# DLRM pair-interaction tower: last reduction and MLP moved into the next chunk, with PSUM banks regrouped as three product slots, one transpose bank and one reduction bank

A Trainium2 kernel in raw Bass, reviewed for correctness before it was run.

## The reference

~~~python
import numpy as np
import jax
import jax.numpy as jnp
def _softmax(x, axis=-1):
    return jax.nn.softmax(x, axis=axis)
def _gelu(x):
    return jax.nn.gelu(x, approximate=True)
def _silu(x):
    return jax.nn.silu(x)
def _sigmoid(x):
    return jax.nn.sigmoid(x)
def _layernorm(x, axis=-1, eps=1e-05):
    m = jnp.mean(x, axis=axis, keepdims=True)
    v = jnp.var(x, axis=axis, keepdims=True)
    return (x - m) / jnp.sqrt(v + eps)
def _scatter_add(tgt, idx, src, axis=0):
    return tgt.at[idx].add(src)
def _segment_sum(src, seg, n):
    return jax.ops.segment_sum(src, seg, n)
kernel_name = 'mk_dlrm_tower_d1_rec_r8_9814b5'
def setup_inputs(seed: int=0):
    np.random.seed(seed)
    _w = jnp.asarray
    def _rec_inputs():
        import jax
        import jax.numpy as jnp
        _tk = jax.random.key(seed)
        dense_ctx = jax.random.normal(jax.random.fold_in(_tk, 190), (2048, 16), jnp.float32)
        ids = jnp.stack([jax.random.randint(jax.random.fold_in(_tk, 200 + f), (2048,), 0, v, jnp.int32) for f, v in enumerate([12500, 1250, 1000, 12500, 125000, 125000, 1000, 125000, 1250, 1000, 12500, 1250, 125000, 12500, 1250, 1000, 12500, 12500, 125000, 12500, 125000, 1000, 1000, 1000, 12500, 12500, 12500, 1250, 1000, 1000, 1000, 12500, 1000, 1250, 12500, 1000, 1000, 1250, 1000, 12500])], axis=1)
        tbl_0 = 0.05 * jax.random.normal(jax.random.fold_in(_tk, 500 + 0), (12500, 32), jnp.float32)
        tbl_1 = 0.05 * jax.random.normal(jax.random.fold_in(_tk, 500 + 1), (1250, 32), jnp.float32)
        tbl_2 = 0.05 * jax.random.normal(jax.random.fold_in(_tk, 500 + 2), (1000, 32), jnp.float32)
        tbl_3 = 0.05 * jax.random.normal(jax.random.fold_in(_tk, 500 + 3), (12500, 32), jnp.float32)
        tbl_4 = 0.05 * jax.random.normal(jax.random.fold_in(_tk, 500 + 4), (125000, 32), jnp.float32)
        tbl_5 = 0.05 * jax.random.normal(jax.random.fold_in(_tk, 500 + 5), (125000, 32), jnp.float32)
        tbl_6 = 0.05 * jax.random.normal(jax.random.fold_in(_tk, 500 + 6), (1000, 32), jnp.float32)
        tbl_7 = 0.05 * jax.random.normal(jax.random.fold_in(_tk, 500 + 7), (125000, 32), jnp.float32)
        tbl_8 = 0.05 * jax.random.normal(jax.random.fold_in(_tk, 500 + 8), (1250, 32), jnp.float32)
        tbl_9 = 0.05 * jax.random.normal(jax.random.fold_in(_tk, 500 + 9), (1000, 32), jnp.float32)
        tbl_10 = 0.05 * jax.random.normal(jax.random.fold_in(_tk, 500 + 10), (12500, 32), jnp.float32)
        tbl_11 = 0.05 * jax.random.normal(jax.random.fold_in(_tk, 500 + 11), (1250, 32), jnp.float32)
        tbl_12 = 0.05 * jax.random.normal(jax.random.fold_in(_tk, 500 + 12), (125000, 32), jnp.float32)
        tbl_13 = 0.05 * jax.random.normal(jax.random.fold_in(_tk, 500 + 13), (12500, 32), jnp.float32)
        tbl_14 = 0.05 * jax.random.normal(jax.random.fold_in(_tk, 500 + 14), (1250, 32), jnp.float32)
        tbl_15 = 0.05 * jax.random.normal(jax.random.fold_in(_tk, 500 + 15), (1000, 32), jnp.float32)
        tbl_16 = 0.05 * jax.random.normal(jax.random.fold_in(_tk, 500 + 16), (12500, 32), jnp.float32)
        tbl_17 = 0.05 * jax.random.normal(jax.random.fold_in(_tk, 500 + 17), (12500, 32), jnp.float32)
        tbl_18 = 0.05 * jax.random.normal(jax.random.fold_in(_tk, 500 + 18), (125000, 32), jnp.float32)
        tbl_19 = 0.05 * jax.random.normal(jax.random.fold_in(_tk, 500 + 19), (12500, 32), jnp.float32)
        tbl_20 = 0.05 * jax.random.normal(jax.random.fold_in(_tk, 500 + 20), (125000, 32), jnp.float32)
        tbl_21 = 0.05 * jax.random.normal(jax.random.fold_in(_tk, 500 + 21), (1000, 32), jnp.float32)
        tbl_22 = 0.05 * jax.random.normal(jax.random.fold_in(_tk, 500 + 22), (1000, 32), jnp.float32)
        tbl_23 = 0.05 * jax.random.normal(jax.random.fold_in(_tk, 500 + 23), (1000, 32), jnp.float32)
        tbl_24 = 0.05 * jax.random.normal(jax.random.fold_in(_tk, 500 + 24), (12500, 32), jnp.float32)
        tbl_25 = 0.05 * jax.random.normal(jax.random.fold_in(_tk, 500 + 25), (12500, 32), jnp.float32)
        tbl_26 = 0.05 * jax.random.normal(jax.random.fold_in(_tk, 500 + 26), (12500, 32), jnp.float32)
        tbl_27 = 0.05 * jax.random.normal(jax.random.fold_in(_tk, 500 + 27), (1250, 32), jnp.float32)
        tbl_28 = 0.05 * jax.random.normal(jax.random.fold_in(_tk, 500 + 28), (1000, 32), jnp.float32)
        tbl_29 = 0.05 * jax.random.normal(jax.random.fold_in(_tk, 500 + 29), (1000, 32), jnp.float32)
        tbl_30 = 0.05 * jax.random.normal(jax.random.fold_in(_tk, 500 + 30), (1000, 32), jnp.float32)
        tbl_31 = 0.05 * jax.random.normal(jax.random.fold_in(_tk, 500 + 31), (12500, 32), jnp.float32)
        tbl_32 = 0.05 * jax.random.normal(jax.random.fold_in(_tk, 500 + 32), (1000, 32), jnp.float32)
        tbl_33 = 0.05 * jax.random.normal(jax.random.fold_in(_tk, 500 + 33), (1250, 32), jnp.float32)
        tbl_34 = 0.05 * jax.random.normal(jax.random.fold_in(_tk, 500 + 34), (12500, 32), jnp.float32)
        tbl_35 = 0.05 * jax.random.normal(jax.random.fold_in(_tk, 500 + 35), (1000, 32), jnp.float32)
        tbl_36 = 0.05 * jax.random.normal(jax.random.fold_in(_tk, 500 + 36), (1000, 32), jnp.float32)
        tbl_37 = 0.05 * jax.random.normal(jax.random.fold_in(_tk, 500 + 37), (1250, 32), jnp.float32)
        tbl_38 = 0.05 * jax.random.normal(jax.random.fold_in(_tk, 500 + 38), (1000, 32), jnp.float32)
        tbl_39 = 0.05 * jax.random.normal(jax.random.fold_in(_tk, 500 + 39), (12500, 32), jnp.float32)
        _rk = jax.random.fold_in(_tk, 7)
        W_top1 = 0.0354441 * jax.random.normal(jax.random.fold_in(_tk, 801), (796, 512), jnp.float32)
        W_top2 = 0.0441942 * jax.random.normal(jax.random.fold_in(_tk, 802), (512, 256), jnp.float32)
        W_top3 = 0.0625 * jax.random.normal(jax.random.fold_in(_tk, 803), (256, 1), jnp.float32)
        b_top1 = jnp.zeros((512,), jnp.float32)
        b_top2 = jnp.zeros((256,), jnp.float32)
        return (dense_ctx, ids, tbl_0, tbl_1, tbl_2, tbl_3, tbl_4, tbl_5, tbl_6, tbl_7, tbl_8, tbl_9, tbl_10, tbl_11, tbl_12, tbl_13, tbl_14, tbl_15, tbl_16, tbl_17, tbl_18, tbl_19, tbl_20, tbl_21, tbl_22, tbl_23, tbl_24, tbl_25, tbl_26, tbl_27, tbl_28, tbl_29, tbl_30, tbl_31, tbl_32, tbl_33, tbl_34, tbl_35, tbl_36, tbl_37, tbl_38, tbl_39, W_top1, b_top1, W_top2, b_top2, W_top3)
    dense_ctx, ids, tbl_0, tbl_1, tbl_2, tbl_3, tbl_4, tbl_5, tbl_6, tbl_7, tbl_8, tbl_9, tbl_10, tbl_11, tbl_12, tbl_13, tbl_14, tbl_15, tbl_16, tbl_17, tbl_18, tbl_19, tbl_20, tbl_21, tbl_22, tbl_23, tbl_24, tbl_25, tbl_26, tbl_27, tbl_28, tbl_29, tbl_30, tbl_31, tbl_32, tbl_33, tbl_34, tbl_35, tbl_36, tbl_37, tbl_38, tbl_39, W_top1, b_top1, W_top2, b_top2, W_top3 = _rec_inputs()
    def _L0_rec_setup():
        import jax, jax.numpy as jnp
        import numpy as np
        NUM_FIELDS = 40
        _I_IDX, _J_IDX = np.triu_indices(NUM_FIELDS, k=1)
        key = jax.random.key(seed)
        k1, k2 = jax.random.split(key)
        batch, num_fields, embed_dim = (1024, NUM_FIELDS, 32)
        num_interactions = num_fields * (num_fields - 1) // 2
        embeddings = jax.random.normal(k1, (batch, num_fields, embed_dim), dtype=jnp.float32)
        W = jax.random.normal(k2, (num_interactions, embed_dim, embed_dim), dtype=jnp.float32)
        return {'embeddings': embeddings, 'W': W}
    _L0_rec_all = _L0_rec_setup()
    _L0_rec_in = {k: v for k, v in _L0_rec_all.items() if k in ('W',)}
    del _L0_rec_all
    return {'dense_ctx': dense_ctx, 'ids': ids, 'tbl_0': tbl_0, 'tbl_1': tbl_1, 'tbl_2': tbl_2, 'tbl_3': tbl_3, 'tbl_4': tbl_4, 'tbl_5': tbl_5, 'tbl_6': tbl_6, 'tbl_7': tbl_7, 'tbl_8': tbl_8, 'tbl_9': tbl_9, 'tbl_10': tbl_10, 'tbl_11': tbl_11, 'tbl_12': tbl_12, 'tbl_13': tbl_13, 'tbl_14': tbl_14, 'tbl_15': tbl_15, 'tbl_16': tbl_16, 'tbl_17': tbl_17, 'tbl_18': tbl_18, 'tbl_19': tbl_19, 'tbl_20': tbl_20, 'tbl_21': tbl_21, 'tbl_22': tbl_22, 'tbl_23': tbl_23, 'tbl_24': tbl_24, 'tbl_25': tbl_25, 'tbl_26': tbl_26, 'tbl_27': tbl_27, 'tbl_28': tbl_28, 'tbl_29': tbl_29, 'tbl_30': tbl_30, 'tbl_31': tbl_31, 'tbl_32': tbl_32, 'tbl_33': tbl_33, 'tbl_34': tbl_34, 'tbl_35': tbl_35, 'tbl_36': tbl_36, 'tbl_37': tbl_37, 'tbl_38': tbl_38, 'tbl_39': tbl_39, 'W_top1': W_top1, 'b_top1': b_top1, 'W_top2': W_top2, 'b_top2': b_top2, 'W_top3': W_top3, 'L0_rec_W': _L0_rec_in['W']}
def reference(dense_ctx, ids, tbl_0, tbl_1, tbl_2, tbl_3, tbl_4, tbl_5, tbl_6, tbl_7, tbl_8, tbl_9, tbl_10, tbl_11, tbl_12, tbl_13, tbl_14, tbl_15, tbl_16, tbl_17, tbl_18, tbl_19, tbl_20, tbl_21, tbl_22, tbl_23, tbl_24, tbl_25, tbl_26, tbl_27, tbl_28, tbl_29, tbl_30, tbl_31, tbl_32, tbl_33, tbl_34, tbl_35, tbl_36, tbl_37, tbl_38, tbl_39, W_top1, b_top1, W_top2, b_top2, W_top3, L0_rec_W):
    import jax
    import jax.numpy as jnp
    def _L0_rec_ref(embeddings, W):
        import jax, jax.numpy as jnp
        import numpy as np
        NUM_FIELDS = 40
        _I_IDX, _J_IDX = np.triu_indices(NUM_FIELDS, k=1)
        vi = embeddings[:, _I_IDX, :]
        vj = embeddings[:, _J_IDX, :]
        return jnp.einsum('bke,kef,bkf->bk', vi, W, vj)
    e = jnp.stack([tbl_0[ids[:, 0]], tbl_1[ids[:, 1]], tbl_2[ids[:, 2]], tbl_3[ids[:, 3]], tbl_4[ids[:, 4]], tbl_5[ids[:, 5]], tbl_6[ids[:, 6]], tbl_7[ids[:, 7]], tbl_8[ids[:, 8]], tbl_9[ids[:, 9]], tbl_10[ids[:, 10]], tbl_11[ids[:, 11]], tbl_12[ids[:, 12]], tbl_13[ids[:, 13]], tbl_14[ids[:, 14]], tbl_15[ids[:, 15]], tbl_16[ids[:, 16]], tbl_17[ids[:, 17]], tbl_18[ids[:, 18]], tbl_19[ids[:, 19]], tbl_20[ids[:, 20]], tbl_21[ids[:, 21]], tbl_22[ids[:, 22]], tbl_23[ids[:, 23]], tbl_24[ids[:, 24]], tbl_25[ids[:, 25]], tbl_26[ids[:, 26]], tbl_27[ids[:, 27]], tbl_28[ids[:, 28]], tbl_29[ids[:, 29]], tbl_30[ids[:, 30]], tbl_31[ids[:, 31]], tbl_32[ids[:, 32]], tbl_33[ids[:, 33]], tbl_34[ids[:, 34]], tbl_35[ids[:, 35]], tbl_36[ids[:, 36]], tbl_37[ids[:, 37]], tbl_38[ids[:, 38]], tbl_39[ids[:, 39]]], axis=1)
    z = _L0_rec_ref(e, L0_rec_W)
    z = z.reshape(z.shape[0], -1)
    h = jnp.concatenate([z, dense_ctx], axis=1)
    h = jnp.maximum(h @ W_top1 + b_top1, 0.0)
    h = jnp.maximum(h @ W_top2 + b_top2, 0.0)
    y = h @ W_top3
    return y
_drawn_inputs = setup_inputs
def setup_inputs(seed=0):
    import zlib
    import numpy as np
    out = dict(_drawn_inputs(seed))
    spreads = {'b_top1': (0.0, 0.1), 'b_top2': (0.0, 0.1)}
    factors = {}
    for name, (base, spread) in spreads.items():
        noise = np.random.default_rng([zlib.crc32(name.encode()), seed]).standard_normal(out[name].shape)
        drawn = base * np.exp(spread * noise) if base else spread * noise
        out[name] = jnp.asarray(drawn.astype(out[name].dtype))
    for name, factor in factors.items():
        out[name] = (out[name] * factor).astype(out[name].dtype)
    return out
~~~

## The kernel before

This version passed the check below.

~~~python
from contextlib import ExitStack
import concourse.bass as bass
from concourse import mybir
from concourse.alu_op_type import AluOpType as ALU
F32 = mybir.dt.float32
BF16 = mybir.dt.bfloat16
I32 = mybir.dt.int32
ACT = mybir.ActivationFunctionType
P = 128
FIELDS = 40
DIM = 32
PER = P // DIM
GROUPS = FIELDS // PER
BATCH = 2048
CHUNK = 512
CHUNKS = BATCH // CHUNK
BT = CHUNK // P
DENSE = 16
UNITS = GROUPS * GROUPS
TILES = 2 * UNITS
BATCH_TILES = 4
REDUCTIONS = TILES // BATCH_TILES
PER_BLOCK = P // (BATCH_TILES * PER)
ZBLOCKS = -(-REDUCTIONS // PER_BLOCK)
ZLAST = 2 * BATCH_TILES * PER
H1, H2 = 512, 256
M1, M2 = H1 // P, H2 // P
GATHER_RING = 5
STACK_RING = 5
RAW_RING = 5
PRODUCT_RING = 4
PIECE_UNITS = 4
PIECES = UNITS // PIECE_UNITS
PCOLS = 2 * P * PIECE_UNITS
X_TILE = ((0, 0), (1, 0), (2, 0), (3, 2))
Y_TILE = ((0, 3), (1, 1), (2, 1), (3, 1))
FIRST_PIECES = (2, 5, 5, 4, 4, 3, 2)
FIRST_PREPARED = (0, 0, 1, 4, 9, 16, 25, 36, 49, 63)
PREPARED = (5, 14, 24, 34, 45, 58)
AHEAD = (84, 87, 91, 96)
def unit_of(u):
    n = int(u ** 0.5)
    k = u - n * n
    g = GROUPS - 1 - n
    return n, g, GROUPS - 1 - k // 2, k % 2
def chunk_order(first, last):
    before = {u: [] for u in range(UNITS + 1)}
    def prepare(at, dc, n):
        for i, part in enumerate(("turn", "rest", "low")):
            before[at + i].append((part, dc, n))
    if first:
        pieces = iter(range(PIECES + 1))
        def weights(at, count):
            for k in [k for k in (next(pieces, None) for _ in range(count)) if k is not None]:
                if k < PIECES:
                    before[at].append(("begin", k))
                if k > 0:
                    before[at].append(("end", k - 1))
        weights(0, FIRST_PIECES[0])
        for n, at in enumerate(FIRST_PREPARED):
            for part in ("turn", "rest", "low"):
                before[at].append((part, 0, n))
            if n + 1 < len(FIRST_PIECES):
                count, behind = FIRST_PIECES[n + 1], max(FIRST_PREPARED[n + 1] - at, 1)
                for i in range(count):
                    weights(at + behind * i // count, 1)
        weights(FIRST_PREPARED[len(FIRST_PIECES) - 1] + 1, PIECES)
    else:
        for n, at in enumerate(PREPARED, 4):
            prepare(at, 0, n)
    if not last:
        for n, at in enumerate(AHEAD):
            prepare(at, 1, n)
    order = []
    for u in range(UNITS):
        order += before[u]
        order.append(("unit", u))
        if u % 2 == 1 and u >= 3:
            order.append(("sum", (u - 3) // 2))
        if u % 16 == 3 and u > 16:
            order.append(("zout", (u - 3) // 16 - 1))
    order += before[UNITS]
    order.append(("sum", REDUCTIONS - 1))
    order.append(("zout", ZBLOCKS - 1))
    order.append(("mlp", 0))
    return order
def tower(nc, dense_t, ids, tables, w_pairs, w1, b1, w2, b2, w3, select, ident, out):
    with ExitStack() as ctx:
        def sb(name, shape, dt):
            return ctx.enter_context(nc.sbuf_tensor(name, shape, dt))
        def ps(name, shape):
            return ctx.enter_context(nc.psum_tensor(name, shape, F32))
        def sem(name):
            return ctx.enter_context(nc.semaphore(name))
        w_main = sb("w_main", [P, TILES * P], BF16)
        w_fine = sb("w_fine", [P, UNITS * P], BF16)
        stack_main = sb("stack_main", [P, STACK_RING, PER, CHUNK], BF16)
        stack_fine = sb("stack_fine", [P, STACK_RING, PER // 2, CHUNK], BF16)
        gathered = sb("gathered", [P, GATHER_RING, BT, P], F32)
        emb = sb("emb", [P, GROUPS, CHUNK], F32)
        parts = sb("parts", [P, 2, 3, CHUNK], BF16)
        rest = sb("rest", [P, CHUNK], F32)
        prod = sb("prod", [P, 2 * PRODUCT_RING, CHUNK], F32)
        z = sb("z", [P, ZBLOCKS, CHUNK], F32)
        w1_sb = sb("w1_sb", [P, ZBLOCKS, H1], F32)
        w2_sb = sb("w2_sb", [P, M1, H2], F32)
        w3_sb = sb("w3_sb", [P, M2], F32)
        b1_sb = sb("b1_sb", [P, M1], F32)
        b2_sb = sb("b2_sb", [P, M2], F32)
        sel = sb("sel", [P, PER_BLOCK, DIM], F32)
        ident_sb = sb("ident_sb", [P, P], F32)
        idx = sb("idx", [P, 2, BT, FIELDS // 2], I32)
        shared = sb("shared", [P, 3 * PCOLS], F32)
        w_raw = ([shared[:, PCOLS * i:PCOLS * (i + 1)] for i in range(2)]
                 + [w1_sb[:, k:k + 2, :].rearrange("p k n -> p (k n)") for k in (0, 2, 4)])
        w_rest = [shared[:, 2 * PCOLS:3 * PCOLS],
                  z[:, ZBLOCKS - 3:ZBLOCKS - 1, :].rearrange("p k b -> p (k b)")]
        h1 = shared[:, 0:M1 * CHUNK].rearrange("p (m n) -> p m n", m=M1)
        h2 = shared[:, M1 * CHUNK:(M1 + M2) * CHUNK].rearrange("p (m n) -> p m n", m=M2)
        t_ps = ps("t_ps", [P, 4, CHUNK])
        turn_ps = ps("turn_ps", [P, 2, CHUNK])
        z_ps = ps("z_ps", [P, 2, CHUNK])
        parts_dram = nc.dram_tensor("parts_scratch", [2, 3, PER, DIM, CHUNK], BF16).ap()
        consts_loaded = sem("consts_loaded")
        ident_loaded = sem("ident_loaded")
        idx_loaded = [sem(f"idx_loaded{i}") for i in range(2)]
        gather_done = [sem(f"gather_done{i}") for i in range(GATHER_RING)]
        turned = sem("turned")
        high_ready = sem("high_ready")
        rest_ready = sem("rest_ready")
        middle_ready = sem("middle_ready")
        low_ready = sem("low_ready")
        parts_stored = [sem(f"parts_stored{i}") for i in range(2)]
        stacked = [sem(f"stacked{i}") for i in range(STACK_RING)]
        t_ready = sem("t_ready")
        p_ready = sem("p_ready")
        summed = sem("summed")
        z_out = sem("z_out")
        dense_loaded = sem("dense_loaded")
        raw_loaded = [sem(f"raw_loaded{i}") for i in range(RAW_RING)]
        w1_loaded = sem("w1_loaded")
        w_high = sem("w_high")
        w_rest_ready = sem("w_rest_ready")
        w_middle = sem("w_middle")
        w_cast = sem("w_cast")
        w_ready = sem("w_ready")
        h1_ready = sem("h1_ready")
        a1_ready = sem("a1_ready")
        h2_ready = sem("h2_ready")
        a2_ready = sem("a2_ready")
        y_ready = sem("y_ready")
        y_copied = sem("y_copied")
        y_stored = sem("y_stored")
        passed = [sem("passed_sp"), sem("passed_pool")]
        N_CONST = 5
        def wait(eng, s, value):
            if not (isinstance(value, int) and value <= 0):
                eng.wait_ge(s, value)
        def wait_alone(eng, s, value):
            wait(eng, s, value)
            if not isinstance(value, int):
                eng.sem_inc(passed[0] if eng is nc.sync else passed[1], 1)
        def chunks(eng, body):
            body(0, chunk_order(True, False))
            with eng.Fori(1, CHUNKS - 1) as c:
                body(c, chunk_order(False, False))
            body(CHUNKS - 1, chunk_order(False, True))
        block = ctx.enter_context(nc.Block())
        @block.sync
        def _(sp):
            def load_piece(k):
                wait_alone(sp, w_rest_ready, k - RAW_RING + 1)
                src = w_pairs[:, PCOLS * k:PCOLS * (k + 1)].rearrange("(o e) n -> o e n", o=1)
                sp.dma_start(w_raw[k % RAW_RING], src.broadcast_to([PER, DIM, PCOLS])).then_inc(raw_loaded[k % RAW_RING], 16)
            def load_idx(c, half):
                lo = (1 - half) * (FIELDS // 2)
                sp.dma_start(idx[:, half], ids[c, :, :, lo:lo + FIELDS // 2]).then_inc(idx_loaded[half], 16)
            def stack(c, n):
                ring, par = n % STACK_RING, n % 2
                wait_alone(sp, low_ready, c * GROUPS + (n + 1))
                m = n - 2
                if m >= 0 or not isinstance(c, int) or c > 0:
                    cc, mm = (c, m) if m >= 0 else (c - 1, m + GROUPS)
                    wait_alone(sp, stacked[mm % STACK_RING], cc * 256 + 128 * (mm // STACK_RING + 1))
                sp.dma_start(parts_dram[par].rearrange("k q e b -> (q e) k b"),
                             parts[:, par]).then_inc(parts_stored[par], 16)
                wait_alone(sp, parts_stored[par], c * 80 + 16 * (n // 2 + 1))
                if n >= STACK_RING:
                    wait_alone(sp, t_ready, c * UNITS + (n - STACK_RING + 1) ** 2)
                else:
                    wait_alone(sp, t_ready, (c - 1) * UNITS + (n + STACK_RING + 1) ** 2)
                for s, k in enumerate((0, 1, 0, 1)):
                    sp.dma_start(stack_main[DIM * s:DIM * (s + 1), ring],
                                 parts_dram[par, k].rearrange("q e b -> e q b")).then_inc(stacked[ring], 16)
                for half in range(2):
                    src = parts_dram[par].rearrange("k (v h) e b -> k h e v b", h=2)
                    for s, k in enumerate((2, 0)):
                        row = 64 * half + DIM * s
                        sp.dma_start(stack_fine[row:row + DIM, ring], src[k, half]).then_inc(stacked[ring], 16)
            load_idx(0, 0)
            sp.dma_start(ident_sb[:, :], ident).then_inc(ident_loaded, 16)
            for k in range(RAW_RING):
                load_piece(k)
            load_idx(0, 1)
            sp.dma_start(sel[:, :, :], select).then_inc(consts_loaded, 16)
            sp.dma_start(w2_sb[:, :, :], w2).then_inc(consts_loaded, 16)
            sp.dma_start(w3_sb[:, :], w3).then_inc(consts_loaded, 16)
            sp.dma_start(b1_sb[:, :], b1).then_inc(consts_loaded, 16)
            sp.dma_start(b2_sb[:, :], b2).then_inc(consts_loaded, 16)
            def body(c, order):
                for step, *a in order:
                    if step == "begin" and a[0] + RAW_RING < PIECES:
                        load_piece(a[0] + RAW_RING)
                    if step == "end" and a[0] == PIECES - 1:
                        sp.wait_ge(w_rest_ready, PIECES)
                        sp.dma_start(w1_sb[:, :, :], w1).then_inc(w1_loaded, 16)
                    if step == "low":
                        dc, n = a
                        stack(c + dc, n)
                        if dc == 1 and n == 0:
                            load_idx(c + 1, 1)
                        if dc == 0 and n == 5:
                            wait_alone(sp, h1_ready, c * M1)
                            sp.dma_start(z[ZLAST:ZLAST + DENSE, ZBLOCKS - 1, :],
                                         dense_t[c]).then_inc(dense_loaded, 16)
                            if order[-2] and ("turn", 1, 0) in order:
                                load_idx(c + 1, 0)
            chunks(sp, body)
        @block.gpsimd
        def _(pool):
            def gather(c, n):
                g, ring, half = GROUPS - 1 - n, n % GATHER_RING, n // GATHER_RING
                if n % GATHER_RING == 0:
                    wait_alone(pool, idx_loaded[half], c * 16 + 16)
                wait_alone(pool, turned, c * GROUPS + (n - GATHER_RING + 1))
                for t in range(BT):
                    for q in range(PER):
                        f = PER * g + q
                        col = f - (1 - half) * (FIELDS // 2)
                        nc.gpsimd.indirect_dma_start(
                            gathered[:, ring, t, DIM * q:DIM * (q + 1)], None, tables[f],
                            bass.IndirectOffsetOnAxis(ap=idx[:, half, t, col:col + 1], axis=0),
                        ).then_inc(gather_done[ring], 16)
            for n in range(GROUPS):
                gather(0, n)
            with pool.Fori(1, CHUNKS) as c:
                for n in range(GROUPS):
                    gather(c, n)
        @block.tensor
        def _(pe):
            def turn(c, n):
                ring = n % GATHER_RING
                uses = 2 if GROUPS == 2 * GATHER_RING else 1
                pe.wait_ge(gather_done[ring], c * (uses * 256) + 256 * (n // GATHER_RING + 1))
                wait(pe, high_ready, c * GROUPS + (n - 1))
                for t in range(BT):
                    last = nc.tensor.transpose(turn_ps[:, n % 2, P * t:P * (t + 1)],
                                               gathered[:, ring, t, :], ident_sb[:, :])
                last.then_inc(turned, 1)
            def main(out_ap, tile, cols, ring, q):
                nc.tensor.matmul(out_ap, w_main[:, P * tile + cols.start:P * tile + cols.stop],
                                 stack_main[:, ring, q, :], start=True, stop=False)
            def fine(out_ap, u, half, cols, ring, q):
                rows = slice(64 * half, 64 * half + 64)
                return nc.tensor.matmul(out_ap, w_fine[rows, P * u + cols.start:P * u + cols.stop],
                                        stack_fine[rows, ring, q // 2, :], start=False, stop=True)
            def unit(c, u, first):
                n, g, h, v = unit_of(u)
                ring, slot = n % STACK_RING, 2 * (u % 2)
                if u == n * n:
                    pe.wait_ge(stacked[ring], c * 256 + 128 * (n // STACK_RING + 1))
                if first and u % PIECE_UNITS == 0:
                    pe.wait_ge(w_ready, u // PIECE_UNITS + 1)
                if u >= 2:
                    wait(pe, p_ready, c * UNITS + (u - 1))
                elif u == 0:
                    wait(pe, a2_ready, c * M2)
                else:
                    wait(pe, y_copied, c)
                if h != g:
                    for half in range(2):
                        main(t_ps[:, slot + half, :], 2 * u + half, slice(0, P), ring, 2 * v + half)
                    for half in range(2):
                        last = fine(t_ps[:, slot + half, :], u, half, slice(0, P), ring, 2 * v + half)
                else:
                    for half, blocks in enumerate((X_TILE, Y_TILE)):
                        for p, q in blocks:
                            cols = slice(DIM * p, DIM * (p + 1))
                            main(t_ps[cols, slot + half, :], 2 * u + half, cols, ring, q)
                        for p, q in blocks:
                            cols = slice(DIM * p, DIM * (p + 1))
                            last = fine(t_ps[cols, slot + half, :], u, half, cols, ring, q)
                last.then_inc(t_ready, 1)
            def sum_pairs(c, b):
                if b == 0:
                    pe.wait_ge(consts_loaded, 16 * N_CONST)
                k, r = b // PER_BLOCK, b % PER_BLOCK
                pe.wait_ge(p_ready, c * UNITS + (2 * b + 2))
                if r == 0 and k >= 2:
                    pe.wait_ge(z_out, c * ZBLOCKS + (k - 1))
                for j in range(BATCH_TILES):
                    at = (BATCH_TILES * b + j) % (2 * PRODUCT_RING)
                    if k < ZBLOCKS - 1:
                        rows, which, start, stop = slice(DIM * j, DIM * (j + 1)), r, r == 0, r == PER_BLOCK - 1
                    else:
                        which = BATCH_TILES * r + j
                        rows, start, stop = slice(0, DIM), which == 0, which == PER_BLOCK - 1
                    last = nc.tensor.matmul(z_ps[rows, k % 2, :], sel[:, which, :], prod[:, at, :],
                                            start=start, stop=stop)
                last.then_inc(summed, 1)
            def mlp(c):
                pe.wait_ge(p_ready, c * UNITS + UNITS)
                pe.wait_ge(w1_loaded, 16)
                for k in range(ZBLOCKS):
                    rows = P
                    if k == ZBLOCKS - 2:
                        pe.wait_ge(z_out, c * ZBLOCKS + (ZBLOCKS - 1))
                    elif k == ZBLOCKS - 1:
                        rows = ZLAST + DENSE
                        pe.wait_ge(z_out, c * ZBLOCKS + ZBLOCKS)
                        pe.wait_ge(dense_loaded, c * 16 + 16)
                    elif k == 0:
                        pe.wait_ge(z_out, c * ZBLOCKS + (ZBLOCKS - 2))
                    for m in range(M1):
                        last = nc.tensor.matmul(t_ps[:, m, :], w1_sb[0:rows, k, P * m:P * (m + 1)],
                                                z[0:rows, k, :], start=(k == 0), stop=(k == ZBLOCKS - 1))
                        if k == ZBLOCKS - 1:
                            last.then_inc(h1_ready, 1)
                pe.wait_ge(a1_ready, c * M1 + M1)
                for m in range(M2):
                    for k in range(M1):
                        last = nc.tensor.matmul(t_ps[:, m, :], w2_sb[:, k, P * m:P * (m + 1)], h1[:, k, :],
                                                start=(k == 0), stop=(k == M1 - 1))
                    last.then_inc(h2_ready, 1)
                pe.wait_ge(a2_ready, c * M2 + M2)
                for k in range(M2):
                    last = nc.tensor.matmul(t_ps[0:1, 2, :], w3_sb[:, k:k + 1], h2[:, k, :],
                                            start=(k == 0), stop=(k == M2 - 1))
                last.then_inc(y_ready, 1)
            pe.wait_ge(ident_loaded, 16)
            def body(c, order):
                for step, *a in order:
                    if step == "turn":
                        turn(c + a[0], a[1])
                    elif step == "unit":
                        unit(c, a[0], isinstance(c, int) and c == 0)
                    elif step == "sum":
                        sum_pairs(c, a[0])
                    elif step == "mlp":
                        mlp(c)
            chunks(pe, body)
        @block.scalar
        def _(act):
            def high(c, n):
                g = GROUPS - 1 - n
                act.wait_ge(turned, c * GROUPS + (n + 1))
                wait(act, p_ready, (c - 1) * UNITS + min(83 + 2 * n, UNITS))
                nc.scalar.copy(emb[:, g, :], turn_ps[:, n % 2, :])
                wait(act, parts_stored[n % 2], c * 80 + 16 * (n // 2))
                nc.scalar.copy(parts[:, n % 2, 0, :], turn_ps[:, n % 2, :]).then_inc(high_ready, 1)
            def middle(c, n):
                act.wait_ge(rest_ready, c * GROUPS + (n + 1))
                nc.scalar.copy(parts[:, n % 2, 1, :], rest[:, :]).then_inc(middle_ready, 1)
            def begin_piece(k):
                raw = w_raw[k % RAW_RING]
                raw_t = raw.rearrange("p (u h n) -> p u h n", h=2, n=P)
                fine_t = w_fine[:, PCOLS // 2 * k:PCOLS // 2 * (k + 1)].rearrange("p (u n) -> p u n", n=P)
                act.wait_ge(raw_loaded[k % RAW_RING], 16 * (k // RAW_RING + 1))
                nc.scalar.copy(w_main[:, PCOLS * k:PCOLS * (k + 1)], raw)
                nc.scalar.copy(fine_t[0:32], raw_t[0:32, :, 0, :])
                nc.scalar.copy(fine_t[64:96], raw_t[64:96, :, 1, :]).then_inc(w_high, 1)
            def end_piece(k):
                act.wait_ge(w_rest_ready, k + 1)
                nc.scalar.copy(w_main[64:128, PCOLS * k:PCOLS * (k + 1)], w_rest[k % 2][64:128, :]).then_inc(w_middle, 1)
            def zout(c, k):
                act.wait_ge(summed, c * REDUCTIONS + min(PER_BLOCK * (k + 1), REDUCTIONS))
                if k == 0:
                    wait(act, h1_ready, c * M1)
                rows = ZLAST if k == ZBLOCKS - 1 else P
                nc.scalar.copy(z[0:rows, k, :], z_ps[0:rows, k % 2, :]).then_inc(z_out, 1)
            def mlp(c):
                act.wait_ge(consts_loaded, 16 * N_CONST)
                for m in range(M1):
                    act.wait_ge(h1_ready, c * M1 + (m + 1))
                    if m == 0:
                        wait(act, y_stored, c * 16)
                    nc.scalar.activation(h1[:, m, :], t_ps[:, m, :], ACT.Relu,
                                         bias=b1_sb[:, m:m + 1]).then_inc(a1_ready, 1)
                for m in range(M2):
                    act.wait_ge(h2_ready, c * M2 + (m + 1))
                    nc.scalar.activation(h2[:, m, :], t_ps[:, m, :], ACT.Relu,
                                         bias=b2_sb[:, m:m + 1]).then_inc(a2_ready, 1)
                act.wait_ge(y_ready, c + 1)
                nc.scalar.copy(h1[0:1, 0, :], t_ps[0:1, 2, :]).then_inc(y_copied, 1)
                act.wait_ge(y_copied, c + 1)
                act.dma_start(out[c], h1[0:1, 0, :]).then_inc(y_stored, 16)
            def body(c, order):
                for step, *a in order:
                    if step == "turn":
                        high(c + a[0], a[1])
                    elif step == "rest":
                        middle(c + a[0], a[1])
                    elif step == "begin":
                        begin_piece(a[0])
                    elif step == "end":
                        end_piece(a[0])
                    elif step == "zout":
                        zout(c, a[0])
                    elif step == "mlp":
                        mlp(c)
            chunks(act, body)
            act.wait_ge(y_stored, 16 * CHUNKS)
        @block.vector
        def _(dve):
            def rest_of(c, n):
                g = GROUPS - 1 - n
                dve.wait_ge(high_ready, c * GROUPS + (n + 1))
                wait(dve, low_ready, c * GROUPS + n)
                nc.vector.tensor_tensor(rest[:, :], emb[:, g, :], parts[:, n % 2, 0, :],
                                        ALU.subtract).then_inc(rest_ready, 1)
            def low_of(c, n):
                dve.wait_ge(middle_ready, c * GROUPS + (n + 1))
                nc.vector.tensor_tensor(parts[:, n % 2, 2, :], rest[:, :], parts[:, n % 2, 1, :],
                                        ALU.subtract).then_inc(low_ready, 1)
            def views(k):
                cols, units = slice(PCOLS * k, PCOLS * (k + 1)), slice(PCOLS // 2 * k, PCOLS // 2 * (k + 1))
                return (w_main[:, cols].rearrange("p (u h n) -> p u h n", h=2, n=P),
                        w_rest[k % 2].rearrange("p (u h n) -> p u h n", h=2, n=P),
                        w_fine[:, units].rearrange("p (u n) -> p u n", n=P))
            def begin_piece(k):
                main_t, _, fine_t = views(k)
                dve.wait_ge(w_high, k + 1)
                wait(dve, w_ready, k - 1)
                nc.vector.tensor_tensor(w_rest[k % 2], w_raw[k % RAW_RING], w_main[:, PCOLS * k:PCOLS * (k + 1)],
                                        ALU.subtract).then_inc(w_rest_ready, 1)
            def end_piece(k):
                main_t, rest_t, fine_t = views(k)
                dve.wait_ge(w_rest_ready, k + 1)
                nc.vector.tensor_copy(fine_t[32:64], rest_t[32:64, :, 0, :]).then_inc(w_cast, 1)
                dve.wait_ge(w_middle, k + 1)
                nc.vector.tensor_tensor(fine_t[96:128], rest_t[96:128, :, 1, :], main_t[96:128, :, 1, :],
                                        ALU.subtract)
                dve.wait_ge(w_cast, k + 1)
                nc.vector.tensor_tensor(fine_t[32:64], rest_t[32:64, :, 0, :], fine_t[32:64],
                                        ALU.subtract).then_inc(w_ready, 1)
            def unit(c, u):
                _, _, h, _ = unit_of(u)
                dve.wait_ge(t_ready, c * UNITS + (u + 1))
                if u >= PRODUCT_RING:
                    dve.wait_ge(summed, c * REDUCTIONS + (u // 2 - 1))
                elif u % 2 == 0:
                    wait(dve, summed, (c - 1) * REDUCTIONS + (REDUCTIONS - 1 + u // 2))
                slot, at = 2 * (u % 2), 2 * (u % PRODUCT_RING)
                second = emb[:, h:h + 1, :].broadcast_to([P, 2, CHUNK])
                nc.vector.tensor_tensor(prod[:, at:at + 2, :], t_ps[:, slot:slot + 2, :], second,
                                        ALU.mult).then_inc(p_ready, 1)
            def body(c, order):
                for step, *a in order:
                    if step == "rest":
                        rest_of(c + a[0], a[1])
                    elif step == "low":
                        low_of(c + a[0], a[1])
                    elif step == "begin":
                        begin_piece(a[0])
                    elif step == "end":
                        end_piece(a[0])
                    elif step == "unit":
                        unit(c, a[0])
            chunks(dve, body)
def pair_number(i, j):
    return i * FIELDS - i * (i + 1) // 2 + (j - i - 1)
def tile_pairs():
    tiles = []
    for u in range(UNITS):
        _, g, h, v = unit_of(u)
        f, s = PER * g, PER * h
        if h != g:
            for half in range(2):
                i = f + 2 * v + half
                tiles.append([(pair_number(i, s + p), False) for p in range(PER)])
        else:
            tiles.append([None, (pair_number(f, f + 1), False), (pair_number(f, f + 2), False),
                          (pair_number(f + 2, f + 3), False)])
            tiles.append([(pair_number(f, f + 3), True), None, (pair_number(f + 1, f + 2), False),
                          (pair_number(f + 1, f + 3), False)])
    return tiles
def z_row(t, p):
    block, t = divmod(t, BATCH_TILES * PER_BLOCK)
    if block < ZBLOCKS - 1:
        return block, DIM * (t % BATCH_TILES) + PER * (t // BATCH_TILES) + p
    return block, PER * t + p
def kernel(**inputs):
    import numpy as np
    import concourse.bacc as bacc
    from concourse.bass_utils import run_bass_kernel_spmd
    a = {k: np.asarray(v) for k, v in inputs.items()}
    pairs = a["L0_rec_W"]
    turned = pairs.transpose(0, 2, 1)
    w_pairs = np.zeros((DIM, TILES, PER, DIM), np.float32)
    w1 = np.zeros((P, ZBLOCKS, H1), np.float32)
    for t, blocks in enumerate(tile_pairs()):
        for p, what in enumerate(blocks):
            if what is None:
                continue
            k, is_turned = what
            w_pairs[:, t, p, :] = turned[k] if is_turned else pairs[k]
            block, row = z_row(t, p)
            w1[row, block] = a["W_top1"][k]
    w1[ZLAST:ZLAST + DENSE, ZBLOCKS - 1] = a["W_top1"][-DENSE:]
    select = np.zeros((P, PER_BLOCK, DIM), np.float32)
    for r in range(PER_BLOCK):
        for p in range(PER):
            select[DIM * p:DIM * (p + 1), r, PER * r + p] = 1.0
    arrays = {
        "dense_t": np.ascontiguousarray(a["dense_ctx"].reshape(CHUNKS, CHUNK, DENSE).transpose(0, 2, 1)),
        "ids": np.ascontiguousarray(a["ids"].reshape(CHUNKS, BT, P, FIELDS).transpose(0, 2, 1, 3)),
        "w_pairs": w_pairs.reshape(DIM, TILES * P),
        "w1": w1,
        "b1": np.ascontiguousarray(a["b_top1"].reshape(M1, P).T),
        "w2": np.ascontiguousarray(a["W_top2"].reshape(M1, P, H2).transpose(1, 0, 2)),
        "b2": np.ascontiguousarray(a["b_top2"].reshape(M2, P).T),
        "w3": np.ascontiguousarray(a["W_top3"].reshape(M2, P).T),
        "select": select,
        "ident": np.eye(P, dtype=np.float32),
    }
    for f in range(FIELDS):
        arrays[f"tbl_{f}"] = np.ascontiguousarray(a[f"tbl_{f}"])
    nc = bacc.Bacc("TRN2", target_bir_lowering=False, num_devices=1)
    aps = {k: nc.dram_tensor(k, v.shape, mybir.dt.from_np(v.dtype), kind="ExternalInput").ap()
           for k, v in arrays.items()}
    out = nc.dram_tensor("y", (CHUNKS, 1, CHUNK), F32, kind="ExternalOutput").ap()
    tower(nc, aps["dense_t"], aps["ids"], [aps[f"tbl_{f}"] for f in range(FIELDS)], aps["w_pairs"], aps["w1"],
          aps["b1"], aps["w2"], aps["b2"], aps["w3"], aps["select"], aps["ident"], out)
    r = run_bass_kernel_spmd(nc, [arrays], core_ids=[0])
    return r.results[0]["y"].reshape(BATCH, 1)
~~~

## The change

The change keeps TensorE busy across chunk borders. The last pair reduction, the last z block and the MLP of a chunk now run after the first few units of the next chunk, so they overlap that chunk's matmuls. PSUM is re-divided for this: `t_ps` becomes a ring of three two-bank slots, while `turn_ps` and `z_ps` shrink to one bank each. The MLP borrows the three slots in the order in which VectorE frees them, and its second and third layers start as each activation slice arrives.

~~~diff
--- before.py
+++ after.py
@@ -25,8 +25,9 @@
 ZLAST = 2 * BATCH_TILES * PER
 H1, H2 = 512, 256
 M1, M2 = H1 // P, H2 // P
 GATHER_RING = 5
+T_RING = 3
 STACK_RING = 5
 RAW_RING = 5
 PRODUCT_RING = 4
 PIECE_UNITS = 4
@@ -37,13 +38,16 @@
 FIRST_PIECES = (2, 5, 5, 4, 4, 3, 2)
 FIRST_PREPARED = (0, 0, 1, 4, 9, 16, 25, 36, 49, 63)
 PREPARED = (5, 14, 24, 34, 45, 58)
 AHEAD = (84, 87, 91, 96)
+MLP_BEHIND = 4
 def unit_of(u):
     n = int(u ** 0.5)
     k = u - n * n
     g = GROUPS - 1 - n
     return n, g, GROUPS - 1 - k // 2, k % 2
+def t_slot(u, first):
+    return (u if first or u >= MLP_BEHIND else u + 1) % T_RING
 def chunk_order(first, last):
     before = {u: [] for u in range(UNITS + 1)}
     def prepare(at, dc, n):
         for i, part in enumerate(("turn", "rest", "low")):
@@ -75,15 +79,19 @@
     for u in range(UNITS):
         order += before[u]
         order.append(("unit", u))
         if u % 2 == 1 and u >= 3:
-            order.append(("sum", (u - 3) // 2))
+            order.append(("sum", 0, (u - 3) // 2))
         if u % 16 == 3 and u > 16:
-            order.append(("zout", (u - 3) // 16 - 1))
+            order.append(("zout", 0, (u - 3) // 16 - 1))
+        if not first:
+            if u == 1:
+                order += [("sum", -1, REDUCTIONS - 1), ("zout", -1, ZBLOCKS - 1)]
+            if u == MLP_BEHIND - 1:
+                order.append(("mlp", -1))
     order += before[UNITS]
-    order.append(("sum", REDUCTIONS - 1))
-    order.append(("zout", ZBLOCKS - 1))
-    order.append(("mlp", 0))
+    if last:
+        order += [("sum", 0, REDUCTIONS - 1), ("zout", 0, ZBLOCKS - 1), ("mlp", 0)]
     return order
 def tower(nc, dense_t, ids, tables, w_pairs, w1, b1, w2, b2, w3, select, ident, out):
     with ExitStack() as ctx:
         def sb(name, shape, dt):
@@ -116,11 +124,11 @@
         w_rest = [shared[:, 2 * PCOLS:3 * PCOLS],
                   z[:, ZBLOCKS - 3:ZBLOCKS - 1, :].rearrange("p k b -> p (k b)")]
         h1 = shared[:, 0:M1 * CHUNK].rearrange("p (m n) -> p m n", m=M1)
         h2 = shared[:, M1 * CHUNK:(M1 + M2) * CHUNK].rearrange("p (m n) -> p m n", m=M2)
-        t_ps = ps("t_ps", [P, 4, CHUNK])
-        turn_ps = ps("turn_ps", [P, 2, CHUNK])
-        z_ps = ps("z_ps", [P, 2, CHUNK])
+        t_ps = ps("t_ps", [P, 2 * T_RING, CHUNK])
+        turn_ps = ps("turn_ps", [P, CHUNK])
+        z_ps = ps("z_ps", [P, CHUNK])
         parts_dram = nc.dram_tensor("parts_scratch", [2, 3, PER, DIM, CHUNK], BF16).ap()
         consts_loaded = sem("consts_loaded")
         ident_loaded = sem("ident_loaded")
         idx_loaded = [sem(f"idx_loaded{i}") for i in range(2)]
@@ -159,8 +167,11 @@
         def wait_alone(eng, s, value):
             wait(eng, s, value)
             if not isinstance(value, int):
                 eng.sem_inc(passed[0] if eng is nc.sync else passed[1], 1)
+        def mlp_banks(units):
+            slots = [t_slot(u, False) for u in range(units - T_RING, units)]
+            return [2 * slot + half for slot in slots for half in range(2)]
         def chunks(eng, body):
             body(0, chunk_order(True, False))
             with eng.Fori(1, CHUNKS - 1) as c:
                 body(c, chunk_order(False, False))
@@ -222,9 +233,9 @@
                         if dc == 0 and n == 5:
                             wait_alone(sp, h1_ready, c * M1)
                             sp.dma_start(z[ZLAST:ZLAST + DENSE, ZBLOCKS - 1, :],
                                          dense_t[c]).then_inc(dense_loaded, 16)
-                            if order[-2] and ("turn", 1, 0) in order:
+                            if ("turn", 1, 0) in order:
                                 load_idx(c + 1, 0)
             chunks(sp, body)
         @block.gpsimd
         def _(pool):
@@ -251,11 +262,11 @@
             def turn(c, n):
                 ring = n % GATHER_RING
                 uses = 2 if GROUPS == 2 * GATHER_RING else 1
                 pe.wait_ge(gather_done[ring], c * (uses * 256) + 256 * (n // GATHER_RING + 1))
-                wait(pe, high_ready, c * GROUPS + (n - 1))
+                wait(pe, high_ready, c * GROUPS + n)
                 for t in range(BT):
-                    last = nc.tensor.transpose(turn_ps[:, n % 2, P * t:P * (t + 1)],
+                    last = nc.tensor.transpose(turn_ps[:, P * t:P * (t + 1)],
                                                gathered[:, ring, t, :], ident_sb[:, :])
                 last.then_inc(turned, 1)
             def main(out_ap, tile, cols, ring, q):
                 nc.tensor.matmul(out_ap, w_main[:, P * tile + cols.start:P * tile + cols.stop],
@@ -265,19 +276,17 @@
                 return nc.tensor.matmul(out_ap, w_fine[rows, P * u + cols.start:P * u + cols.stop],
                                         stack_fine[rows, ring, q // 2, :], start=False, stop=True)
             def unit(c, u, first):
                 n, g, h, v = unit_of(u)
-                ring, slot = n % STACK_RING, 2 * (u % 2)
+                ring, slot = n % STACK_RING, 2 * t_slot(u, first)
                 if u == n * n:
                     pe.wait_ge(stacked[ring], c * 256 + 128 * (n // STACK_RING + 1))
                 if first and u % PIECE_UNITS == 0:
                     pe.wait_ge(w_ready, u // PIECE_UNITS + 1)
-                if u >= 2:
-                    wait(pe, p_ready, c * UNITS + (u - 1))
-                elif u == 0:
-                    wait(pe, a2_ready, c * M2)
-                else:
-                    wait(pe, y_copied, c)
+                if first or u < MLP_BEHIND or u >= MLP_BEHIND + T_RING:
+                    wait(pe, p_ready, c * UNITS + (u - T_RING + 1))
+                elif u == MLP_BEHIND + 1:
+                    pe.wait_ge(y_copied, c)
                 if h != g:
                     for half in range(2):
                         main(t_ps[:, slot + half, :], 2 * u + half, slice(0, P), ring, 2 * v + half)
                     for half in range(2):
@@ -295,47 +304,46 @@
                 if b == 0:
                     pe.wait_ge(consts_loaded, 16 * N_CONST)
                 k, r = b // PER_BLOCK, b % PER_BLOCK
                 pe.wait_ge(p_ready, c * UNITS + (2 * b + 2))
-                if r == 0 and k >= 2:
-                    pe.wait_ge(z_out, c * ZBLOCKS + (k - 1))
+                if r == 0:
+                    wait(pe, z_out, c * ZBLOCKS + k)
                 for j in range(BATCH_TILES):
                     at = (BATCH_TILES * b + j) % (2 * PRODUCT_RING)
                     if k < ZBLOCKS - 1:
                         rows, which, start, stop = slice(DIM * j, DIM * (j + 1)), r, r == 0, r == PER_BLOCK - 1
                     else:
                         which = BATCH_TILES * r + j
                         rows, start, stop = slice(0, DIM), which == 0, which == PER_BLOCK - 1
-                    last = nc.tensor.matmul(z_ps[rows, k % 2, :], sel[:, which, :], prod[:, at, :],
+                    last = nc.tensor.matmul(z_ps[rows, :], sel[:, which, :], prod[:, at, :],
                                             start=start, stop=stop)
                 last.then_inc(summed, 1)
-            def mlp(c):
-                pe.wait_ge(p_ready, c * UNITS + UNITS)
-                pe.wait_ge(w1_loaded, 16)
+            def mlp(c, units, banks):
+                if isinstance(c, int):
+                    pe.wait_ge(w1_loaded, 16)
+                pe.wait_ge(dense_loaded, c * 16 + 16)
                 for k in range(ZBLOCKS):
-                    rows = P
-                    if k == ZBLOCKS - 2:
-                        pe.wait_ge(z_out, c * ZBLOCKS + (ZBLOCKS - 1))
-                    elif k == ZBLOCKS - 1:
-                        rows = ZLAST + DENSE
-                        pe.wait_ge(z_out, c * ZBLOCKS + ZBLOCKS)
-                        pe.wait_ge(dense_loaded, c * 16 + 16)
-                    elif k == 0:
-                        pe.wait_ge(z_out, c * ZBLOCKS + (ZBLOCKS - 2))
+                    rows = P if k < ZBLOCKS - 1 else ZLAST + DENSE
+                    if k in (0, ZBLOCKS - 2, ZBLOCKS - 1):
+                        pe.wait_ge(z_out, c * ZBLOCKS + max(k + 1, ZBLOCKS - 2))
                     for m in range(M1):
-                        last = nc.tensor.matmul(t_ps[:, m, :], w1_sb[0:rows, k, P * m:P * (m + 1)],
+                        if k == 0 and m % 2 == 0:
+                            pe.wait_ge(p_ready, units + (m // 2 - 2))
+                        last = nc.tensor.matmul(t_ps[:, banks[m], :], w1_sb[0:rows, k, P * m:P * (m + 1)],
                                                 z[0:rows, k, :], start=(k == 0), stop=(k == ZBLOCKS - 1))
                         if k == ZBLOCKS - 1:
                             last.then_inc(h1_ready, 1)
-                pe.wait_ge(a1_ready, c * M1 + M1)
-                for m in range(M2):
-                    for k in range(M1):
-                        last = nc.tensor.matmul(t_ps[:, m, :], w2_sb[:, k, P * m:P * (m + 1)], h1[:, k, :],
+                pe.wait_ge(p_ready, units)
+                for k in range(M1):
+                    pe.wait_ge(a1_ready, c * M1 + (k + 1))
+                    for m in range(M2):
+                        last = nc.tensor.matmul(t_ps[:, banks[M1 + m], :], w2_sb[:, k, P * m:P * (m + 1)], h1[:, k, :],
                                                 start=(k == 0), stop=(k == M1 - 1))
-                    last.then_inc(h2_ready, 1)
-                pe.wait_ge(a2_ready, c * M2 + M2)
+                        if k == M1 - 1:
+                            last.then_inc(h2_ready, 1)
                 for k in range(M2):
-                    last = nc.tensor.matmul(t_ps[0:1, 2, :], w3_sb[:, k:k + 1], h2[:, k, :],
+                    pe.wait_ge(a2_ready, c * M2 + (k + 1))
+                    last = nc.tensor.matmul(t_ps[0:1, banks[0], :], w3_sb[:, k:k + 1], h2[:, k, :],
                                             start=(k == 0), stop=(k == M2 - 1))
                 last.then_inc(y_ready, 1)
             pe.wait_ge(ident_loaded, 16)
             def body(c, order):
@@ -344,21 +352,22 @@
                         turn(c + a[0], a[1])
                     elif step == "unit":
                         unit(c, a[0], isinstance(c, int) and c == 0)
                     elif step == "sum":
-                        sum_pairs(c, a[0])
+                        sum_pairs(c + a[0], a[1])
                     elif step == "mlp":
-                        mlp(c)
+                        units = UNITS if a[0] == 0 else MLP_BEHIND
+                        mlp(c + a[0], c * UNITS + units, mlp_banks(units))
             chunks(pe, body)
         @block.scalar
         def _(act):
             def high(c, n):
                 g = GROUPS - 1 - n
                 act.wait_ge(turned, c * GROUPS + (n + 1))
                 wait(act, p_ready, (c - 1) * UNITS + min(83 + 2 * n, UNITS))
-                nc.scalar.copy(emb[:, g, :], turn_ps[:, n % 2, :])
+                nc.scalar.copy(emb[:, g, :], turn_ps[:, :])
                 wait(act, parts_stored[n % 2], c * 80 + 16 * (n // 2))
-                nc.scalar.copy(parts[:, n % 2, 0, :], turn_ps[:, n % 2, :]).then_inc(high_ready, 1)
+                nc.scalar.copy(parts[:, n % 2, 0, :], turn_ps[:, :]).then_inc(high_ready, 1)
             def middle(c, n):
                 act.wait_ge(rest_ready, c * GROUPS + (n + 1))
                 nc.scalar.copy(parts[:, n % 2, 1, :], rest[:, :]).then_inc(middle_ready, 1)
             def begin_piece(k):
@@ -376,23 +385,23 @@
                 act.wait_ge(summed, c * REDUCTIONS + min(PER_BLOCK * (k + 1), REDUCTIONS))
                 if k == 0:
                     wait(act, h1_ready, c * M1)
                 rows = ZLAST if k == ZBLOCKS - 1 else P
-                nc.scalar.copy(z[0:rows, k, :], z_ps[0:rows, k % 2, :]).then_inc(z_out, 1)
-            def mlp(c):
+                nc.scalar.copy(z[0:rows, k, :], z_ps[0:rows, :]).then_inc(z_out, 1)
+            def mlp(c, banks):
                 act.wait_ge(consts_loaded, 16 * N_CONST)
                 for m in range(M1):
                     act.wait_ge(h1_ready, c * M1 + (m + 1))
                     if m == 0:
                         wait(act, y_stored, c * 16)
-                    nc.scalar.activation(h1[:, m, :], t_ps[:, m, :], ACT.Relu,
+                    nc.scalar.activation(h1[:, m, :], t_ps[:, banks[m], :], ACT.Relu,
                                          bias=b1_sb[:, m:m + 1]).then_inc(a1_ready, 1)
                 for m in range(M2):
                     act.wait_ge(h2_ready, c * M2 + (m + 1))
-                    nc.scalar.activation(h2[:, m, :], t_ps[:, m, :], ACT.Relu,
+                    nc.scalar.activation(h2[:, m, :], t_ps[:, banks[M1 + m], :], ACT.Relu,
                                          bias=b2_sb[:, m:m + 1]).then_inc(a2_ready, 1)
                 act.wait_ge(y_ready, c + 1)
-                nc.scalar.copy(h1[0:1, 0, :], t_ps[0:1, 2, :]).then_inc(y_copied, 1)
+                nc.scalar.copy(h1[0:1, 0, :], t_ps[0:1, banks[0], :]).then_inc(y_copied, 1)
                 act.wait_ge(y_copied, c + 1)
                 act.dma_start(out[c], h1[0:1, 0, :]).then_inc(y_stored, 16)
             def body(c, order):
                 for step, *a in order:
@@ -404,11 +413,11 @@
                         begin_piece(a[0])
                     elif step == "end":
                         end_piece(a[0])
                     elif step == "zout":
-                        zout(c, a[0])
+                        zout(c + a[0], a[1])
                     elif step == "mlp":
-                        mlp(c)
+                        mlp(c + a[0], mlp_banks(UNITS if a[0] == 0 else MLP_BEHIND))
             chunks(act, body)
             act.wait_ge(y_stored, 16 * CHUNKS)
         @block.vector
         def _(dve):
@@ -445,13 +454,11 @@
                                         ALU.subtract).then_inc(w_ready, 1)
             def unit(c, u):
                 _, _, h, _ = unit_of(u)
                 dve.wait_ge(t_ready, c * UNITS + (u + 1))
-                if u >= PRODUCT_RING:
-                    dve.wait_ge(summed, c * REDUCTIONS + (u // 2 - 1))
-                elif u % 2 == 0:
-                    wait(dve, summed, (c - 1) * REDUCTIONS + (REDUCTIONS - 1 + u // 2))
-                slot, at = 2 * (u % 2), 2 * (u % PRODUCT_RING)
+                if u % 2 == 0:
+                    wait(dve, summed, c * REDUCTIONS + (u // 2 - 1))
+                slot, at = 2 * t_slot(u, isinstance(c, int) and c == 0), 2 * (u % PRODUCT_RING)
                 second = emb[:, h:h + 1, :].broadcast_to([P, 2, CHUNK])
                 nc.vector.tensor_tensor(prod[:, at:at + 2, :], t_ps[:, slot:slot + 2, :], second,
                                         ALU.mult).then_inc(p_ready, 1)
             def body(c, order):
~~~

## The check

The check is the build for the chip, then a run in the instruction-level simulator with its race detector on. The run must end, and the outputs must be finite and agree with the reference within bounds. The ways it can end:

A. it passes
B. a data race: two accesses to the same memory (SBUF, PSUM or DRAM) that nothing orders, a PSUM bank conflict among them
C. a semaphore race: a wait that different increments can meet, or an increment or clear that is not ordered with a wait and can change what the wait sees
D. deadlock or hang: instructions wait on each other for ever, whether the build finds the cycle, the simulator stops, or the run times out
E. NaN or inf turns up in an output or on the way
F. wrong values: finite, but they differ from the reference by more than the check allows
G. a read of memory that was never written or still holds another tile's data, or an access out of bounds
H. the build refuses the kernel: no space, an operand or instruction that the hardware rules do not allow, or a check of the builder such as low-precision accumulation
I. the chip stops the program with an error

## The review, before the run

**PSUM space.** `t_ps` takes 6 banks, `turn_ps` 1 and `z_ps` 1, which makes 8. It fits.

**t_ps slots.** Chunk 0 ends with units 97, 98, 99 on slots 1, 2, 0. Later chunks put units 0 to 3 on slots 1, 2, 0, 1. Unit u waits for `p_ready` of `c * UNITS + (u - T_RING + 1)`, so units 0, 1, 2 wait for 97, 98, 99, and unit 3 waits for unit 0. Each matches its slot's last reader.

**MLP banks.** `mlp_banks(4)` gives [4,5,0,1,2,3].
- m=0 waits for units-2 (unit 1, slot 2), m=2 for units-1 (unit 2, slot 0), and layer 2 for unit 3 (slot 1). Safe.
- Unit 4 reuses banks 2 and 3 after PE has waited for both `a2_ready` counts.
- Unit 5 reuses banks 4 and 5 after `y_copied`.
- Unit 6 reuses banks 0 and 1, released by `a1_ready`.
- The tail MLP uses [2,3,4,5,0,1], which fits units 97 to 99.

**turn_ps.** `wait(pe, high_ready, c * GROUPS + n)` holds each transpose until ScalarE has made both copies of the previous one. Safe.

**z_ps.** Sum 8k waits for `z_out` of `c * ZBLOCKS + k`, and zout k-1 waits for 8k sums. Sum 48 and the deferred sum 49 share the bank with nothing between them. Sum 0 of the next chunk waits for all seven zouts. Safe.

**prod ring.** Even u waits for `summed` of `c * REDUCTIONS + (u//2 - 1)`. Unit 0 needs sum 48 and unit 2 needs sum 49, which PE issues after unit 1. Odd units are covered by the preceding even one. No cycle.

**z, dense, h1.** zout(c,0) and the dense load wait for `h1_ready` of `c * M1`, so the deferred MLP has read z first. `dense_loaded` for the next chunk cannot rise before that. `y_stored` guards h1.

**Deadlock.** At the border PE runs units 0 and 1, sum 49, units 2 and 3, sum 0, then the MLP. ScalarE runs zout 6, then its MLP, before the next `high`. SP's dense wait comes at group 5, after stacks 0 to 5. No loop found.

**Least trust: w1_sb.** SP writes it by `sp.dma_start(w1_sb[:, :, :], w1).then_inc(w1_loaded, 16)` when the last weight piece ends, around unit 26 of chunk 0. The only wait on `w1_loaded` is now conditional:

`if isinstance(c, int): pe.wait_ge(w1_loaded, 16)`

The caller passes `c + a[0]`. Chunk 0's order has no mlp step any more. Its MLP runs in the first trip of `Fori(1, CHUNKS - 1)` as `mlp(c - 1)`, where c is a runtime value and the guard is false. Chunk 1's MLP, on the second trip, skips it too. The first wait PE meets is in the tail body, for chunk 2.

Nothing else covers it:
- No other line waits on `w1_loaded`.
- `dense_loaded` belongs to another DMA, issued near unit 16, before w1.
- `w_rest_ready` orders only the issue of the w1 load after its buffers are free.
- The later `stacked` counts come from other DMAs on the SP queue, and the Trainium skill's page "DMA: Bandwidth & Descriptors" says a later DMA's completion says nothing about an earlier one's.

So `w1_sb[0:rows, k, ...]` in layer 1 is a read with no order against the DMA write. In simulated time the data has probably landed long before, so values would be right; the race detector should still object. The version before waited in every MLP.

**Numerics.** The same sums are formed; only issue order changes.

Chances: A 12%, B 79%, C 2%, D 3%, E 0.5%, F 1%, G 1%, H 1%, I 0.5%.

Forecast: B

## The result

The version passed the check.

## Which parts matter

Each of these was run through the same check:

- the change without its part at lines 226 to 279 (from `if order[-2] and ("turn", 1, 0) in order:`) of the kernel before: was refused by the build ("IndexError: too many indices for AP: access pattern is 2-dimensional, but 3 were indexed /   line 362, in _: chunks(pe, body) /   line 175, in chunks: body(0, chunk_order(True, False))")
- the change without its part at lines 299 to 337 (from `if r == 0 and k >= 2:`) of the kernel before: was refused by the build ("IndexError: too many indices for AP: access pattern is 2-dimensional, but 3 were indexed /   line 361, in _: chunks(pe, body) /   line 175, in chunks: body(0, chunk_order(True, False))")
- the change without its part at lines 387 to 453 (from `nc.scalar.activation(h1[:, m, :], t_ps[:, m, :], ACT.Relu,`) of the kernel before: was refused by the build ("IndexError: index -1 for dimension 1 is out of range [0, 7) for [128, 7, 512]. Note bass does not support negative indexing. /   line 420, in _: chunks(act, body) /   line 177, in chunks: body(c, chunk_order(False, False))")

## Why

The pass came from the whole version. The three runs with a part left out were refused at build. Two stopped at "IndexError: too many indices for AP: access pattern is 2-dimensional, but 3 were indexed": old three-index code met the new two-dimensional banks. The third stopped at "index -1 for dimension 1 is out of range [0, 7)", because the old `zout(c, a[0])` took the new -1 offset as a block number. They show that the parts belong together and test no wait.

**w1_sb.** This is the place that looked broken. `if isinstance(c, int): pe.wait_ge(w1_loaded, 16)` is skipped in both loop trips if the loop's `c` is a runtime value, as the code's other `isinstance` tests imply. Chunk 0's MLP runs in the first trip, so PE then reads `w1_sb` without having waited on `w1_loaded`.

There is an indirect order. SP issues the w1 load before unit 26 of chunk 0 (`("end", 24)`). Groups 7, 8 and 9 are stacked later, from units 36, 49 and 63 on. PE waits for their full counts at units 49, 64 and 81 with `pe.wait_ge(stacked[ring], c * 256 + 128 * (n // STACK_RING + 1))`. For group 7 that is 256, all eight DMAs of group 2 and all eight of group 7.

The Trainium skill's page "DMA: Bandwidth & Descriptors" says each engine's semaphore increment lands only after every earlier write from that engine. It also says the number of engines is the largest k up to 16 that divides both slowest dims. As the code writes them, both sides of the w1 load have 128 rows outermost and both sides of each stack DMA 32, so by that rule both use all 16. A full later count therefore implies that w1 has landed. If the later DMAs used fewer engines, or none followed, the argument would fail (not run).

The printed result does not show whether the race detector follows this rule, takes a queue as first-in first-out, or accepts the access for another reason.

**t_ps.** In a later chunk the MLP's banks are [4,5,0,1,2,3].
- Layer 1 takes slots 2 and 0 after `pe.wait_ge(p_ready, units + (m // 2 - 2))`, that is after units 1 and 2.
- Layer 2 takes slot 1 after `pe.wait_ge(p_ready, units)`, after unit 3.
- Unit 4 reuses banks 2 and 3, released by both `a2_ready` counts.
- Unit 5 reuses 4 and 5 after `pe.wait_ge(y_copied, c)`.
- Unit 6 reuses 0 and 1, released by `a1_ready`.

Without the `y_copied` wait, unit 5 could overwrite y in bank 4 before ScalarE copied it (not run).

**turn_ps and z_ps.** One bank replaces two, so each wait moved one step later: `wait(pe, high_ready, c * GROUPS + n)` and `wait(pe, z_out, c * ZBLOCKS + k)`. With the old counts, n - 1 and k - 1, PE could write the bank while ScalarE still had to copy it (not run).

**prod.** Unit 0 reuses the columns of unit 96, read by sum 48. Unit 2 reuses those of unit 98, read by sum 49. `wait(dve, summed, c * REDUCTIONS + (u // 2 - 1))` asks for exactly these. PE issues sum 49 after unit 1, and VectorE asks for it only at unit 2, so no cycle closes.

**z and dense rows.** `zout(c, 0)` and the dense load both wait for `h1_ready` of `c * M1`, so the late MLP has finished reading z first.

## On a chip

The simulator pass does not settle the w1 order on a chip: it rests on the load and later DMAs of the SP queue really using the same 16 engines, which follows from their row counts and the rule on the Trainium skill's page "DMA: Bandwidth & Descriptors" but was not run. For a DMA that reads what an earlier DMA wrote, the same page advises waiting on the first DMA's own semaphore and not relying on a shared queue. Here the reader is PE, and in the loop trips the code does not wait on the load's own semaphore.

## The review in hindsight

The review forecast B and the version passed. It saw correctly that no PE wait on `w1_loaded` stands before the MLPs of chunks 0 and 1, and its bank, ring and deadlock counts hold.

The step that went wrong is: "The later `stacked` counts come from other DMAs on the SP queue, and the Trainium skill's page "DMA: Bandwidth & Descriptors" says a later DMA's completion says nothing about an earlier one's." The cited page is narrower. Its example is a later DMA on one engine against an earlier one on sixteen, and the same passage says each engine's increment lands only after that engine's earlier writes.

The review assumed the one-engine case without working out the engine counts. The shapes give them: 128 rows for `w1_sb[:, :, :]`, and 32 rows for `stack_main[DIM * s:DIM * (s + 1), ring]` and `stack_fine[row:row + DIM, ring]`, hence 16 engines each by the page's rule. It also did not place the waits. Units 49, 64 and 81 of chunk 0 need full counts of DMAs issued after w1, long before the first MLP. That count would have moved weight from B to A before any run, though not to certainty, since the detector's rule is not shown.

## What to carry to other kernels

When a wait on a load disappears, list the later waits that the reader still makes and ask whether one of them implies the load. For DMAs issued from SP or ACT, work out how many engines each one uses: unless a wait that the issuing engine made before the later DMA already implies the earlier one, a full count of a later DMA can cover an earlier one of the same queue only on engines that both use, so a later one-engine DMA proves little and a sixteen-engine one may prove all. Where a ring shrinks from two buffers to one, check that each wait count moved by one step. A direct wait on the load's own semaphore avoids the argument altogether.
